# Flattening the chunk schedule of the first attention phase and the weight-load loop of the phase between the layers

A Trainium2 kernel in raw Bass, reviewed for correctness before it was run.

## The reference

~~~python
import numpy as np
import jax
import jax.numpy as jnp
def _softmax(x, axis=-1):
    return jax.nn.softmax(x, axis=axis)
def _gelu(x):
    return jax.nn.gelu(x, approximate=True)
def _silu(x):
    return jax.nn.silu(x)
def _sigmoid(x):
    return jax.nn.sigmoid(x)
def _layernorm(x, axis=-1, eps=1e-05):
    m = jnp.mean(x, axis=axis, keepdims=True)
    v = jnp.var(x, axis=axis, keepdims=True)
    return (x - m) / jnp.sqrt(v + eps)
def _scatter_add(tgt, idx, src, axis=0):
    return tgt.at[idx].add(src)
def _segment_sum(src, seg, n):
    return jax.ops.segment_sum(src, seg, n)
kernel_name = 'mk_prb_d2_jaxref_r4_c83c49'
def setup_inputs(seed: int=0):
    np.random.seed(seed)
    _w = jnp.asarray
    def _L0_attn_setup():
        import jax, jax.numpy as jnp
        import numpy as np
        DIM = 256
        MULT = 1
        HID = DIM * MULT
        C = 8.0
        key = jax.random.key(seed)
        k_x, k_wa, k_wx, k_lam = jax.random.split(key, 4)
        B, T = (8, 1024)
        x = jax.random.normal(k_x, (B, T, DIM), dtype=jnp.float32)
        std = DIM ** (-0.5)
        Wa = jax.random.normal(k_wa, (HID, DIM), dtype=jnp.float32) * std
        Wx = jax.random.normal(k_wx, (HID, DIM), dtype=jnp.float32) * std
        ba = jnp.zeros((HID,), dtype=jnp.float32)
        bx = jnp.zeros((HID,), dtype=jnp.float32)
        lo = float(np.log(0.9 / 0.1))
        hi = float(np.log(0.999 / 0.001))
        Lam = jax.random.uniform(k_lam, (HID,), dtype=jnp.float32, minval=lo, maxval=hi)
        return {'x': x, 'Wa': Wa, 'Wx': Wx, 'ba': ba, 'bx': bx, 'Lam': Lam}
    _L0_attn_in = _L0_attn_setup()
    def _L0_ffn_setup():
        import jax, jax.numpy as jnp
        import numpy as np
        N_HEAD, N_ACTIVE, D_MODEL, D_ATTN = (16, 4, 256, 64)
        key = jax.random.key(seed)
        ks = jax.random.split(key, 12)
        s = 0.02
        B, S = (2, 1024)
        return {'x': jax.random.normal(ks[0], (B, S, D_MODEL), dtype=jnp.float32), 'Wq': jax.random.normal(ks[1], (D_MODEL, N_HEAD * D_ATTN), dtype=jnp.float32) * s, 'bq': jnp.zeros((N_HEAD * D_ATTN,), dtype=jnp.float32), 'Wk': jax.random.normal(ks[2], (D_MODEL, N_HEAD * D_ATTN), dtype=jnp.float32) * s, 'bk': jnp.zeros((N_HEAD * D_ATTN,), dtype=jnp.float32), 'Wv': jax.random.normal(ks[3], (D_MODEL, N_HEAD * D_ATTN), dtype=jnp.float32) * s, 'bv': jnp.zeros((N_HEAD * D_ATTN,), dtype=jnp.float32), 'Wr': jax.random.normal(ks[4], (D_MODEL, N_HEAD), dtype=jnp.float32) * s, 'br': jnp.zeros((N_HEAD,), dtype=jnp.float32), 'Wo': jax.random.normal(ks[5], (N_ACTIVE * D_ATTN, D_MODEL), dtype=jnp.float32) * s, 'bo': jnp.zeros((D_MODEL,), dtype=jnp.float32)}
    _L0_ffn_in = _L0_ffn_setup()
    def _L1_attn_setup():
        import jax, jax.numpy as jnp
        import numpy as np
        D_MODEL = 256
        NUM_HEADS = 16
        D_HEAD = D_MODEL // NUM_HEADS
        NEG_BIG = 10000000000.0
        key = jax.random.key(seed)
        ks = jax.random.split(key, 9)
        d = D_MODEL
        scale = 1.0 / np.sqrt(d)
        inp = {'x': jax.random.normal(ks[0], (2, 512, d), dtype=jnp.float32), 'W_q': jax.random.normal(ks[1], (d, d), dtype=jnp.float32) * scale, 'b_q': jnp.zeros((d,), dtype=jnp.float32), 'W_k': jax.random.normal(ks[2], (d, d), dtype=jnp.float32) * scale, 'b_k': jnp.zeros((d,), dtype=jnp.float32), 'W_v': jax.random.normal(ks[3], (d, d), dtype=jnp.float32) * scale, 'b_v': jnp.zeros((d,), dtype=jnp.float32), 'W_o': jax.random.normal(ks[4], (d, d), dtype=jnp.float32) * scale, 'b_o': jnp.zeros((d,), dtype=jnp.float32)}
        return inp
    _L1_attn_in = _L1_attn_setup()
    def _L1_ffn_setup():
        import jax, jax.numpy as jnp
        import numpy as np
        DIM = 256
        def _reference_tuple_inner(x, W_r, W_k, W_v, mu_r, mu_k):
            B, T, C = x.shape
            x_prev = jnp.concatenate([jnp.zeros((B, 1, C), x.dtype), x[:, :-1, :]], axis=1)
            xr = mu_r * x + (1.0 - mu_r) * x_prev
            xk = mu_k * x + (1.0 - mu_k) * x_prev
            r = jax.nn.sigmoid(jnp.einsum('btc,dc->btd', xr, W_r))
            k = jnp.einsum('btc,dc->btd', xk, W_k)
            k_act = jnp.square(jax.nn.relu(k))
            out = r * jnp.einsum('btc,dc->btd', k_act, W_v)
            new_state = x[:, -1, :]
            return (out, new_state)
        key = jax.random.key(seed)
        ks = jax.random.split(key, 6)
        B, T, C = (8, 512, DIM)
        x = jax.random.normal(ks[0], (B, T, C), dtype=jnp.float32)
        s = 1.0 / np.sqrt(C)
        W_r = jax.random.uniform(ks[1], (C, C), jnp.float32, -s, s)
        W_k = jax.random.uniform(ks[2], (C, C), jnp.float32, -s, s)
        W_v = jax.random.uniform(ks[3], (C, C), jnp.float32, -s, s)
        mu_r = jax.random.uniform(ks[4], (C,), jnp.float32)
        mu_k = jax.random.uniform(ks[5], (C,), jnp.float32)
        return {'x': x, 'W_r': W_r, 'W_k': W_k, 'W_v': W_v, 'mu_r': mu_r, 'mu_k': mu_k}
    _L1_ffn_in = _L1_ffn_setup()
    _d = {'L0_attn_x': _L0_attn_in['x'], 'L0_attn_Wa': _L0_attn_in['Wa'], 'L0_attn_Wx': _L0_attn_in['Wx'], 'L0_attn_ba': _L0_attn_in['ba'], 'L0_attn_bx': _L0_attn_in['bx'], 'L0_attn_Lam': _L0_attn_in['Lam'], 'L0_ffn_Wq': _L0_ffn_in['Wq'], 'L0_ffn_bq': _L0_ffn_in['bq'], 'L0_ffn_Wk': _L0_ffn_in['Wk'], 'L0_ffn_bk': _L0_ffn_in['bk'], 'L0_ffn_Wv': _L0_ffn_in['Wv'], 'L0_ffn_bv': _L0_ffn_in['bv'], 'L0_ffn_Wr': _L0_ffn_in['Wr'], 'L0_ffn_br': _L0_ffn_in['br'], 'L0_ffn_Wo': _L0_ffn_in['Wo'], 'L0_ffn_bo': _L0_ffn_in['bo'], 'L1_attn_W_q': _L1_attn_in['W_q'], 'L1_attn_b_q': _L1_attn_in['b_q'], 'L1_attn_W_k': _L1_attn_in['W_k'], 'L1_attn_b_k': _L1_attn_in['b_k'], 'L1_attn_W_v': _L1_attn_in['W_v'], 'L1_attn_b_v': _L1_attn_in['b_v'], 'L1_attn_W_o': _L1_attn_in['W_o'], 'L1_attn_b_o': _L1_attn_in['b_o'], 'L1_ffn_W_r': _L1_ffn_in['W_r'], 'L1_ffn_W_k': _L1_ffn_in['W_k'], 'L1_ffn_W_v': _L1_ffn_in['W_v'], 'L1_ffn_mu_r': _L1_ffn_in['mu_r'], 'L1_ffn_mu_k': _L1_ffn_in['mu_k']}
    _x0 = _d['L0_attn_x']
    _d['L0_attn_x'] = jax.random.normal(jax.random.fold_in(jax.random.key(seed), 1), (4, 2048, 256), dtype=_x0.dtype)
    del _x0
    return _d
def reference(L0_attn_x, L0_attn_Wa, L0_attn_Wx, L0_attn_ba, L0_attn_bx, L0_attn_Lam, L0_ffn_Wq, L0_ffn_bq, L0_ffn_Wk, L0_ffn_bk, L0_ffn_Wv, L0_ffn_bv, L0_ffn_Wr, L0_ffn_br, L0_ffn_Wo, L0_ffn_bo, L1_attn_W_q, L1_attn_b_q, L1_attn_W_k, L1_attn_b_k, L1_attn_W_v, L1_attn_b_v, L1_attn_W_o, L1_attn_b_o, L1_ffn_W_r, L1_ffn_W_k, L1_ffn_W_v, L1_ffn_mu_r, L1_ffn_mu_k):
    def _L0_attn_ref(x, Wa, Wx, ba, bx, Lam):
        import jax, jax.numpy as jnp
        import numpy as np
        DIM = 256
        MULT = 1
        HID = DIM * MULT
        C = 8.0
        r = jax.nn.sigmoid(jnp.einsum('btd,dh->bth', x, Wa) + ba)
        i = jax.nn.sigmoid(jnp.einsum('btd,dh->bth', x, Wx) + bx)
        a = jax.nn.sigmoid(Lam)
        at = a * jnp.exp(-r * jnp.log(jnp.asarray(C, x.dtype)))
        bt = jnp.sqrt(1.0 - at * at) * (i * x)
        def combine(e1, e2):
            a1, b1 = e1
            a2, b2 = e2
            return (a2 * a1, a2 * b1 + b2)
        _, y = jax.lax.associative_scan(combine, (at, bt), axis=1)
        return y
    def _L0_ffn_ref(x, Wq, bq, Wk, bk, Wv, bv, Wr, br, Wo, bo):
        import jax, jax.numpy as jnp
        import numpy as np
        N_HEAD, N_ACTIVE, D_MODEL, D_ATTN = (16, 4, 256, 64)
        B, S, D = x.shape
        H, K, dh = (N_HEAD, N_ACTIVE, D_ATTN)
        dist = jax.nn.softmax(jnp.mean(x @ Wr + br, axis=1), axis=-1)
        top_vals, top_idx = jax.lax.top_k(dist, K)
        sparse = jnp.zeros_like(dist).at[jnp.arange(B)[:, None], top_idx].set(top_vals)
        gates_all = jax.nn.softmax(sparse, axis=1)
        g = jnp.take_along_axis(gates_all, top_idx, axis=1)[:, :, None, None]
        def proj(W, b):
            return (x @ W + b).reshape(B, S, H, dh).transpose(0, 2, 1, 3)
        Q, Kt, V = (proj(Wq, bq), proj(Wk, bk), proj(Wv, bv))
        idx = top_idx[:, :, None, None]
        Qk = jnp.take_along_axis(Q, idx, axis=1) * g
        Kk = jnp.take_along_axis(Kt, idx, axis=1) * g
        Vk = jnp.take_along_axis(V, idx, axis=1) * g
        scores = jnp.einsum('bksd,bktd->bkst', Qk, Kk) / jnp.sqrt(jnp.float32(dh))
        attn = jax.nn.softmax(scores, axis=-1)
        out = jnp.einsum('bkst,bktd->bksd', attn, Vk)
        out = out.transpose(0, 2, 1, 3).reshape(B, S, K * dh)
        return out @ Wo + bo
    def _L1_attn_ref(x, W_q, b_q, W_k, b_k, W_v, b_v, W_o, b_o):
        import jax, jax.numpy as jnp
        import numpy as np
        D_MODEL = 256
        NUM_HEADS = 16
        D_HEAD = D_MODEL // NUM_HEADS
        NEG_BIG = 10000000000.0
        B, S, d = x.shape
        H, Dh = (NUM_HEADS, D_HEAD)
        Q = x @ W_q + b_q
        K = x @ W_k + b_k
        V = x @ W_v + b_v
        Qh = Q.reshape(B, S, H, Dh).transpose(0, 2, 1, 3)
        Kh = K.reshape(B, S, H, Dh).transpose(0, 2, 1, 3)
        Vh = V.reshape(B, S, H, Dh).transpose(0, 2, 1, 3)
        scores = jnp.einsum('bhid,bhjd->bhij', Qh, Kh) / jnp.sqrt(jnp.asarray(Dh, dtype=x.dtype))
        causal = jnp.tril(jnp.ones((S, S), dtype=x.dtype))
        scores = scores * causal - NEG_BIG * (1.0 - causal)
        attn = jax.nn.softmax(scores, axis=-1)
        vals = jnp.einsum('bhij,bhjd->bhid', attn, Vh)
        vals = vals.transpose(0, 2, 1, 3).reshape(B, S, d)
        return vals @ W_o + b_o
    def _L1_ffn_ref(x, W_r, W_k, W_v, mu_r, mu_k):
        import jax, jax.numpy as jnp
        import numpy as np
        DIM = 256
        def _reference_tuple_inner(x, W_r, W_k, W_v, mu_r, mu_k):
            B, T, C = x.shape
            x_prev = jnp.concatenate([jnp.zeros((B, 1, C), x.dtype), x[:, :-1, :]], axis=1)
            xr = mu_r * x + (1.0 - mu_r) * x_prev
            xk = mu_k * x + (1.0 - mu_k) * x_prev
            r = jax.nn.sigmoid(jnp.einsum('btc,dc->btd', xr, W_r))
            k = jnp.einsum('btc,dc->btd', xk, W_k)
            k_act = jnp.square(jax.nn.relu(k))
            out = r * jnp.einsum('btc,dc->btd', k_act, W_v)
            new_state = x[:, -1, :]
            return (out, new_state)
        return _reference_tuple_inner(x, W_r, W_k, W_v, mu_r, mu_k)[0]
    x = L0_attn_x
    xn = _layernorm(x, axis=-1)
    x = x + _L0_attn_ref(xn, L0_attn_Wa, L0_attn_Wx, L0_attn_ba, L0_attn_bx, L0_attn_Lam) + _L0_ffn_ref(xn, L0_ffn_Wq, L0_ffn_bq, L0_ffn_Wk, L0_ffn_bk, L0_ffn_Wv, L0_ffn_bv, L0_ffn_Wr, L0_ffn_br, L0_ffn_Wo, L0_ffn_bo)
    xn = _layernorm(x, axis=-1)
    x = x + _L1_attn_ref(xn, L1_attn_W_q, L1_attn_b_q, L1_attn_W_k, L1_attn_b_k, L1_attn_W_v, L1_attn_b_v, L1_attn_W_o, L1_attn_b_o) + _L1_ffn_ref(xn, L1_ffn_W_r, L1_ffn_W_k, L1_ffn_W_v, L1_ffn_mu_r, L1_ffn_mu_k)
    return x
_drawn_inputs = setup_inputs
def setup_inputs(seed=0):
    import zlib
    import numpy as np
    out = dict(_drawn_inputs(seed))
    spreads = {'L0_attn_ba': (0.0, 0.8),
     'L0_attn_bx': (0.0, 0.573),
     'L0_ffn_bq': (0.0, 2.0),
     'L0_ffn_bk': (0.0, 2.0),
     'L0_ffn_bv': (0.0, 0.8),
     'L0_ffn_br': (0.0, 0.8),
     'L0_ffn_bo': (0.0, 0.1),
     'L1_attn_b_q': (0.0, 0.8),
     'L1_attn_b_k': (0.0, 2.0),
     'L1_attn_b_v': (0.0, 0.1),
     'L1_attn_b_o': (0.0, 0.1)}
    factors = {'L0_attn_Lam': 8.0,
     'L0_ffn_Wq': 64.0,
     'L0_ffn_Wk': 64.0,
     'L0_ffn_Wv': 57.193,
     'L0_ffn_Wr': 8.0,
     'L0_ffn_Wo': 8.0,
     'L1_ffn_W_r': 4.384,
     'L1_ffn_mu_r': 8.0}
    for name, (base, spread) in spreads.items():
        noise = np.random.default_rng([zlib.crc32(name.encode()), seed]).standard_normal(out[name].shape)
        drawn = base * np.exp(spread * noise) if base else spread * noise
        out[name] = jnp.asarray(drawn.astype(out[name].dtype))
    for name, factor in factors.items():
        out[name] = (out[name] * factor).astype(out[name].dtype)
    return out
~~~

## The kernel before

This version passed the check below.

Parts that the change does not touch are left out, as marked.

~~~python
from contextlib import ExitStack
import numpy as np
import concourse.bass as bass
from concourse import mybir
ALU = mybir.AluOpType
ACT = mybir.ActivationFunctionType
AX = mybir.AxisListType
F32 = mybir.dt.float32
F32R = mybir.dt.float32r
BF16 = mybir.dt.bfloat16
U32 = mybir.dt.uint32
P = 128
B, T, D = 4, 2048, 256
C = D // P
BLOCK = 512
S = BLOCK // P
QB = T // BLOCK
NBLK = B * QB
KT = T // P
H0, K0, DH0 = 16, 4, 64
H1, DH1 = 16, 16
G1 = 4
EPS = 1e-5
LN8 = float(np.log(np.float32(8.0)))
LOWEST = -3.0e38
# ... lines 26 to 36 left out
def pipelined(e, n, unroll, body, ahead=1, behind=1):
    last = n // unroll - 1
    def edge(current):
        def at(d):
            t = current + d
            return Step(t // unroll, t % unroll, unroll) if 0 <= t < n else None
        body(at)
    for t in range(-ahead, unroll + behind):
# ... lines 45 to 56 left out
def names(nc, ctx, phase):
    def sb(name, shape, dt=F32):
        return ctx.enter_context(nc.sbuf_tensor(f"{phase}_{name}", shape, dt))
    def pb(name, shape, dt=F32):
        return ctx.enter_context(nc.psum_tensor(f"{phase}_{name}", shape, dt))
    def sem(name, n=None):
        if n is None:
            return ctx.enter_context(nc.semaphore(f"{phase}_{name}"))
        return [ctx.enter_context(nc.semaphore(f"{phase}_{name}{i}")) for i in range(n)]
    return sb, pb, sem
def tokens_of(tile, t):
    return tile[:, :, t * BLOCK:(t + 1) * BLOCK] if isinstance(t, int) else tile[:, :, bass.ds(t * BLOCK, BLOCK)]
def at_step(view, index):
    return view[bass.ds(index, 1)].squeeze(0) if not isinstance(index, int) else view[index]
def constants(nc, ident, fold, upper):
    with ExitStack() as ctx:
# ... lines 73 to 91 left out
def recurrence(nc, x, Wa, Wx, ba, bx, Lam, xnT, yT, means, ident, passed):
    x_v = x.rearrange("b (q s p) d -> (b q) p s d", p=P, s=S)
    yT_v = yT.rearrange("(c p) (t n) -> t p c n", p=P, n=BLOCK)
    with ExitStack() as ctx:
# ... lines 96 to 111 left out
        block_sum, seq_sum = sb("block_sum", [P, C, QB]), sb("seq_sum", [P, C])
        weights_in = sem("weights_in")
        consts, prepared = sem("consts"), sem("prepared")
        x_in = sem("x_in", 2)
# ... lines 116 to 123 left out
        def _(e):
# ... lines 125 to 138 left out
            for w, v in ((wa, Wa), (wx, Wx)):
                e.dma_start(w[:], v.rearrange("(c p) h -> p c h", p=P)).then_inc(weights_in, 16)
            for w, v in ((bias_r, ba), (bias_i, bx), (lam, Lam)):
                e.dma_start(w[:], v.rearrange("(c p) -> p c", p=P), allow_slow_non_contiguous=True).then_inc(weights_in, 16)
            pipelined(e, NBLK, 4, body, ahead=3)
            for slot in range(2):
# ... lines 145 to 147 left out
        def _(e):
            e.memset(eps[:], EPS).then_inc(consts, 1)
            e.memset(quarter[:], 0.25).then_inc(consts, 1)
            e.wait_ge(weights_in, 16 * 5)
            e.tensor_scalar(bias_r[:], bias_r[:], 0.5, None, ALU.mult).then_inc(prepared, 1)
            e.tensor_scalar(bias_i[:], bias_i[:], 0.5, None, ALU.mult).then_inc(prepared, 1)
# ... lines 154 to 159 left out
            def body(at_):
                far, cur, prev = at_(2), at_(0), at_(-1)
                if far is not None:
                    s = far
                    e.wait_ge(x_in[s.slot], (s.turn + 1) * 16)
                    wait(e, normed, s.t * S)
# ... lines 166 to 171 left out
                if prev is not None:
# ... lines 173 to 176 left out
                    e.scalar_tensor_tensor(out=drive[:], in0=tanh_i[:, s.slot], scalar=1.0, in1=xt[:, s.slot],
                                           op0=ALU.add, op1=ALU.mult).then_inc(driven, 1)
                if far is not None:
                    s = far
                    e.wait_ge(deviation, s.t + 1)
                    e.reciprocal(inv[:], dev[:]).then_inc(inverse, 1)
# ... lines 183 to 187 left out
                if prev is not None:
# ... lines 189 to 195 left out
                    for c in range(C):
                        start = 0.0 if s.q == 0 else y[:, 1 - s.slot, c, BLOCK - 1:BLOCK]
                        e.tensor_tensor_scan(y[:, s.slot, c], at[:, s.slot, c], drive[:, c], start,
                                             ALU.mult, ALU.add).then_inc(scanned, 1)
# ... lines 200 to 216 left out
        def _(e):
            e.wait_ge(weights_in, 16 * 5)
            e.wait_ge(prepared, 2)
            e.activation(decay[:], lam[:], ACT.Exp, scale=-1.0).then_inc(prepared, 1)
# ... lines 221 to 224 left out
            def body(at_):
                far, nxt, cur, prev = at_(2), at_(1), at_(0), at_(-1)
                if far is not None:
                    e.wait_ge(stats, (far.t + 1) * 2 * S)
                    wait(e, inverse, far.t)
                    e.activation(dev[:], mv[:, :, 1], ACT.Sqrt, bias=eps[:, 0:1]).then_inc(deviation, 1)
                if prev is not None:
# ... lines 232 to 275 left out
        def _(e):
            e.wait_ge(weights_in, 16 * 5)
            def body(at_):
                nxt, cur = at_(1), at_(0)
# ... lines 280 to 299 left out
def route(nc, means, Wr, br, chosen, gates):
    with ExitStack() as ctx:
# ... lines 302 to 305 left out
        best, place = sb("best", [B, 8]), sb("place", [B, 8], U32)
        ex, rest, norm, gate = sb("ex", [B, K0]), sb("rest", [B, 1]), sb("norm", [B, 1]), sb("gate", [B, K0])
        lin = pb("lin", [B, BLOCK])
        loaded, projected, step, exp_done, stored = (sem("loaded"), sem("projected"), sem("step"),
# ... lines 310 to 326 left out
        def _(e):
# ... lines 328 to 330 left out
            e.activation(ex[:], best[:, 0:K0], ACT.Exp, bias=neg[:, 0:1], accum_out=norm[:]).then_inc(exp_done, 1)
            e.activation(rest[:], neg[:], ACT.Exp).then_inc(exp_done, 1)
        @block.vector
        def _(e):
# ... lines 335 to 350 left out
            e.wait_ge(exp_done, 3)
            link(e.tensor_scalar(rest[:], rest[:], float(H0 - K0), None, ALU.mult))
            link(e.tensor_tensor(norm[:], norm[:], rest[:], ALU.add))
            link(e.reciprocal(norm[:], norm[:]))
            link(e.tensor_scalar(gate[:], ex[:], norm[:, 0:1], None, ALU.mult))
def project0(nc, xnT, Wq, Wk, Wv, bq, bk, bv, chosen, qk_hi, qk_lo, v0, passed):
    hi_v, lo_v = (a.rearrange("r (b o u) d (q n) -> b q r (u d) o n", b=B, o=2, n=BLOCK) for a in (qk_hi, qk_lo))
    v0_v = v0.rearrange("b p (q s) e -> b q p s e", s=S)
    with ExitStack() as ctx:
# ... lines 360 to 376 left out
        STORES = 4 + 1
        LOADS = K0 * 6
        SPREAD = {1: (0, 1), 2: (2, 3)}
# ... lines 380 to 386 left out
        def _(e):
            e.dma_start(picks[:], chosen.rearrange("(o n) -> o n", o=1)).then_inc(picks_in, 16)
            e.wait_ge(picks_in, 16)
            def weights(b, ranks):
                wait(e, w_lo_ready, b * 3)
                wait(e, bias_ready, b * 2)
                for k in ranks:
                    h = e.value_load(picks[0:1, bass.ds(b * K0 + k, 1)], min_val=0, max_val=H0 - 1)
                    for n, v in enumerate((Wq, Wk, Wv)):
                        e.dma_start(stage[:, n, :, k * DH0:(k + 1) * DH0],
                                    at_step(v.rearrange("(c p) (h d) -> h p c d", p=P, d=DH0), h)).then_inc(staged, 16)
# ... lines 398 to 496 left out
def attend0(nc, qk_hi, qk_lo, v0, gates, o0, ident, fold, passed):
    units = B * K0
    n_blocks = units * QB
    RA = DH0 + DH0 // 2
    RING = 8
    BANKS, CBANKS = 3, 3
# ... lines 503 to 507 left out
    NV, NP = len(by_vector) - 1, len(by_pool) - 1
    def additions(tiles, x):
        return max(tiles.index(x), 1)
    with ExitStack() as ctx:
# ... lines 512 to 537 left out
        LOADS = 9
        block = ctx.enter_context(nc.Block())
        @block.sync
        def _(e):
            def load(s):
                wait(e, pv_done, (s.b - 1) * QB * KT)
                half, i = DH0 // 2, s.side
                h, l = at_step(hi_v, s.b), at_step(lo_v, s.b)
                for dst, src in ((ka[0:DH0, i], h[1]), (ka[DH0:RA, i], h[1, 0:half]), (qa[0:DH0, i], h[0]),
                                 (qa[DH0:RA, i], l[0, 0:half]), (qb[0:half, i], l[0, half:DH0]), (qb[half:RA, i], h[0]),
                                 (kb[0:half, i], h[1, half:DH0]), (kb[half:RA, i], l[1])):
                    e.dma_start(dst.bitcast(F32), src).then_inc(unit_in[i], 16)
                e.dma_start(v[:, i], at_step(at_step(v0_v, s.b // K0), s.b % K0)).then_inc(unit_in[i], 16)
            def body(at):
                first, mid, prev = at(4), at(1), at(-1)
                if first is not None and first.q == 0:
                    load(first)
                if mid is not None:
                    e.wait_ge(row_ready, mid.t + 1)
                    e.dma_start(qb[RA:RA + 1, mid.side, mid.q * BLOCK:(mid.q + 1) * BLOCK].bitcast(F32)
                                .rearrange("o (s p) -> o s p", s=S), row[:, mid.slot].bitcast(F32)).then_inc(row_in[mid.slot], 16)
                if prev is not None:
                    e.wait_ge(out_ready, prev.t + 1)
                    hold(e, passed)
                    e.dma_start(at_step(at_step(o0_v, prev.b // K0), prev.b % K0)[prev.q], out[:, prev.slot]).then_inc(out_stored[prev.slot], 16)
            e.dma_start(gate[:], gates.partition_broadcast(P)).then_inc(gates_in, 16)
            pipelined(e, n_blocks, 2 * QB, body, ahead=4)
            for slot in range(2):
                e.wait_ge(out_stored[slot], 16 * n_blocks // 2)
        before = [x - BANKS if x >= BANKS else max(y for y in range(KT) if y % BANKS == x) - KT for x in range(KT)]
        chunk_before = [x - CBANKS if x >= CBANKS else max(y for y in range(KT) if y % CBANKS == x) - KT for x in range(KT)]
        VALUES_AT = {4: (0, 2), 8: (2, 6), 12: (6, 10), KT - 1: (10, KT - 2)}
        beside = [1] * KT
        rest = KT - sum(beside)
        @block.tensor
        def _(e):
            e.wait_ge(consts, 2)
            def chunk(s, x):
                j, kc = x // QB, x % QB
                if x == 0:
                    e.wait_ge(unit_in[s.side], (s.uses + 1) * 16 * LOADS)
                wait(e, chunk_read, s.t * KT + chunk_before[x] + 1)
                e.matmul(chunk_ps[:, x % CBANKS], qa[:, s.side, s.q * BLOCK + j * P:s.q * BLOCK + (j + 1) * P],
                         ka[:, s.side, kc * BLOCK:(kc + 1) * BLOCK], start=True, stop=True).then_inc(chunk_ready, 1)
            def pv(s, x):
                if x == 0:
                    wait(e, u_ready, s.t)
                e.wait_ge(exp_done, s.t * KT + x + 1)
                half = slice(x % 2 * DH0, x % 2 * DH0 + DH0)
                e.matmul(pv_ps[half, :], v[:, s.side, x], probs[:, x % RING], start=(x < 2), stop=(x >= KT - 2))\
                    .then_inc(pv_done, 1)
            def finish(s, j, rows):
                if j == 0:
                    e.wait_ge(u_ready, s.t + 1)
                    e.wait_ge(summed, s.t + 1)
                    wait(e, out_ready, s.t)
                    e.wait_ge(row_ready, rows)
                e.matmul(fold_ps[:, j * DH0:(j + 1) * DH0], u[:, j * P:(j + 1) * P], fold, start=True, stop=True)
                e.matmul(fold_ps[:, S * DH0 + j:S * DH0 + j + 1], sums[:, s.slot, j * P:(j + 1) * P], ones[:],
                         start=True, stop=True).then_inc(folded, 1)
            def body(at):
                far, mid, cur, prev = at(2), at(1), at(0), at(-1)
                c = 0
                for x in range(KT):
                    if cur is not None:
                        if x == 0:
                            e.wait_ge(row_in[cur.slot], (cur.turn + 1) * 16)
                        wait(e, exp_done, cur.t * KT + before[x] + 1)
                        for half, (k_, q_) in enumerate(((ka, qa), (kb, qb))):
                            mm = e.matmul(score_ps[:, x % BANKS], k_[:, cur.side, x * P:(x + 1) * P],
                                          q_[:, cur.side, cur.q * BLOCK:(cur.q + 1) * BLOCK], start=(half == 0), stop=(half == 1))
                        mm.then_inc(scores_ready, 1)
                    if far is not None:
                        for _ in range(beside[x]):
                            chunk(far, c)
                            c += 1
                    if mid is not None and x == 1:
                        e.wait_ge(peaked, mid.t + 1)
                        wait(e, row_ready, mid.t)
                        wait(e, out_ready, mid.t - 2)
                        e.transpose(row_ps, peak[:], ident).then_inc(peak_turned, 1)
                    if cur is not None and x in VALUES_AT:
                        for y in range(*VALUES_AT[x]):
                            pv(cur, y)
                    if prev is not None and 4 <= x < 4 + S:
                        finish(prev, x - 4, n_blocks if mid is None else mid.t + 1)
                if far is not None:
                    for _ in range(rest):
                        chunk(far, c)
                        c += 1
                if cur is not None:
                    pv(cur, KT - 2)
                    pv(cur, KT - 1)
            pipelined(e, n_blocks, 2 * QB, body, ahead=2)
        @block.scalar
        def _(e):
            def body(at):
                s = at(0)
                if s is None:
                    return
                if s.q == 0:
                    e.wait_ge(staged, (s.b + 1) * 2)
                for x in range(KT):
                    e.wait_ge(scores_ready, s.t * KT + x + 1)
                    old, back = (s.t, x - RING) if x >= RING else (s.t - 1, x - RING + KT)
                    wait(e, pv_done, s.t * KT + x - RING + 1)
                    tiles, sem_, n = (by_vector, added_v, NV) if back in by_vector else (by_pool, added_p, NP)
                    wait(e, sem_, old * n + additions(tiles, back))
                    e.activation(probs[:, x % RING], score_ps[:, x % BANKS], ACT.Exp,
                                 scale=scale_u[:, s.side:s.side + 1]).then_inc(exp_done, 1)
                e.wait_ge(pv_done, (s.t + 1) * KT)
                wait(e, folded, s.t * S)
                e.activation(u[:], pv_ps[:], ACT.Copy).then_inc(u_ready, 1)
            pipelined(e, n_blocks, 2 * QB, body, ahead=0, behind=1)
        @block.gpsimd
        def _(e):
            def body(at):
                s = at(0)
                if s is None:
                    return
                for m in range(1, len(by_pool)):
                    x = by_pool[m]
                    e.wait_ge(exp_done, s.t * KT + x + 1)
                    if m == 1:
                        wait(e, summed, s.t)
                        a = probs[:, by_pool[0] % RING]
                    else:
                        e.wait_ge(added_p, s.t * NP + m - 1)
                        a = sum_p[:]
# ... lines 667 to 669 left out
        def _(e):
# ... lines 671 to 676 left out
            e.wait_ge(scaled, 2)
            def read(s, x):
                e.wait_ge(chunk_ready, s.t * KT + x + 1)
                if x == 0:
                    wait(e, peaked, s.t)
                e.tensor_reduce(part[:, x // QB, x % QB:x % QB + 1], chunk_ps[:, x % CBANKS], AX.X, ALU.max).then_inc(chunk_read, 1)
            def add(s, x):
                m = by_vector.index(x)
                if m == 0:
                    return
                e.wait_ge(exp_done, s.t * KT + x + 1)
                if m == 1:
                    wait(e, summed, s.t)
                    a = probs[:, by_vector[0] % RING]
                else:
                    e.wait_ge(added_v, s.t * NV + m - 1)
                    a = sum_v[:]
                e.tensor_tensor(sum_v[:], a, probs[:, x % RING], ALU.add).then_inc(added_v, 1)
            def total(s):
                e.wait_ge(added_p, (s.t + 1) * NP)
                e.wait_ge(added_v, (s.t + 1) * NV)
                wait(e, folded, (s.t - 1) * S)
                e.tensor_tensor(sums[:, s.slot], sum_v[:], sum_p[:], ALU.add).then_inc(summed, 1)
            def normalise(s):
                e.wait_ge(folded, (s.t + 1) * S)
                e.reciprocal(inv[:], fold_ps[:, S * DH0:S * DH0 + S]).then_inc(inverted, 1)
                e.wait_ge(inverted, s.t * 2 + 1)
                e.tensor_scalar(factor[:], inv[:], gate_u[:, s.side:s.side + 1], None, ALU.mult).then_inc(inverted, 1)
                e.wait_ge(inverted, s.t * 2 + 2)
                wait(e, out_stored[s.slot], s.turn * 16)
                e.tensor_tensor(out[:, s.slot], fold_ps[:, 0:S * DH0].rearrange("p (s d) -> p s d", s=S),
                                factor[:].unsqueeze(2).broadcast_to([P, S, DH0]), ALU.mult).then_inc(out_ready, 1)
            def body(at):
                far, mid, cur, prev = at(2), at(1), at(0), at(-1)
                c = 0
                if mid is not None and mid.q == 0:
                    wait(e, exp_done, (mid.b - 1) * QB * KT)
                    e.tensor_copy(scale_u[:, mid.side:mid.side + 1], scale[:, bass.ds(mid.b, 1)]).then_inc(staged, 1)
                    e.tensor_copy(gate_u[:, mid.side:mid.side + 1], gate[:, bass.ds(mid.b, 1)]).then_inc(staged, 1)
                for x in range(KT):
                    if far is not None:
                        for _ in range(beside[x]):
                            read(far, c)
                            c += 1
                    if mid is not None and x == 2:
                        e.wait_ge(peak_turned, mid.t + 1)
                        wait(e, row_in[mid.slot], mid.turn * 16)
                        e.tensor_copy(row[:, mid.slot], row_ps).then_inc(row_ready, 1)
                    if cur is not None and x - 3 in by_vector:
                        add(cur, x - 3)
                    if prev is not None and x == 1:
                        total(prev)
                    if prev is not None and x == 9:
                        normalise(prev)
                if far is not None:
                    for _ in range(rest):
                        read(far, c)
                        c += 1
                    e.wait_ge(chunk_read, (far.t + 1) * KT)
                    wait(e, peak_turned, far.t)
                    e.tensor_reduce(peak[:], part[:], AX.X, ALU.max, negate=True).then_inc(peaked, 1)
                if cur is not None:
                    for x in (KT - 3, KT - 2, KT - 1):
                        if x in by_vector:
                            add(cur, x)
            pipelined(e, n_blocks, 2 * QB, body, ahead=2)
def between(nc, x, o0, yT, W_o0, b_o0, Wq, Wk, Wv, bq, bk, bv, b_o1, W_r, W_k, W_v, mu_r, mu_k, ident, parts1, v1, base, passed):
    x_v = x.rearrange("b (q s p) d -> (b q) p s d", p=P, s=S)
    o0_v = o0.rearrange("(t s p) e -> t p s e", p=P, s=S)
    yT_v = yT.rearrange("(c p) (t n) -> t p c n", p=P, n=BLOCK)
    parts_v = parts1.rearrange("a r b (o p) (q n) -> b q a r p o n", p=P, n=BLOCK)
    v1_v = v1.rearrange("(b g) p (q s) e -> b q g p s e", b=B, s=S)
    base_v = base.rearrange("(t s p) d -> t p s d", p=P, s=S)
    HV = 2 * DH1
    with ExitStack() as ctx:
        sb, pb, sem = names(nc, ctx, "between")
        wo = sb("wo", [P, C, D])
        whole, w_hi, w_lo = sb("whole", [P, 3, C, D]), sb("w_hi", [P, 3, C, D], F32R), sb("w_lo", [P, 3, C, D], F32R)
        natural = sb("natural", [P, 3, C, D])
        turned_w = sb("turned_w", [P, 3, C, D])
        bias = sb("bias", [P, 4])
        mu, nu = sb("mu", [P, 2, C]), sb("nu", [P, 2, C])
        bo0, bo1, bias_v = sb("bo0", [P, D]), sb("bo1", [P, D]), sb("bias_v", [P, D])
        eps = sb("eps", [P, 1])
        xin, oin, yin = sb("xin", [P, 2, S, D]), sb("oin", [P, 2, S, D]), sb("yin", [P, 2, C, BLOCK])
        ot = sb("ot", [P, C, BLOCK])
        x_bias, x2, x2_bias = sb("x_bias", [P, S, D]), sb("x2", [P, S, D]), sb("x2_bias", [P, 2, S, D])
# ... lines 764 to 768 left out
        share = sb("share", [P, 2, C, BLOCK])
        mix = sb("mix", [P, 2, 2, C, BLOCK])
        parts = sb("parts", [P, 2, 3, 4, BLOCK], BF16)
        left = sb("left", [P, 4, BLOCK])
        relu, act = sb("relu", [P, C, BLOCK]), sb("act", [P, C, BLOCK])
        tanh_r = sb("tanh_r", [P, S, D])
        ff, total = sb("ff", [P, S, D]), sb("total", [P, S, D])
        vs = sb("vs", [P, 2, S, H1, HV])
        turn_ps, x2_ps = pb("turn_ps", [P, C, BLOCK]), pb("x2_ps", [P, S, D])
        even_ps, odd_ps = pb("even_ps", [P, 2, BLOCK]), pb("odd_ps", [P, 2, BLOCK])
        weights_in, prepared, w_turned, w_ready = sem("weights_in"), sem("prepared"), sem("w_turned"), sem("w_ready")
        x_in, o_in, y_in = sem("x_in", 2), sem("o_in", 2), sem("y_in", 2)
        w_hi_ready, w_lo_ready = sem("w_hi_ready"), sem("w_lo_ready")
        o_turned, ot_ready, x2_summed = sem("o_turned"), sem("ot_ready"), sem("x2_summed")
        xs_hi_ready, xs_lo_ready = sem("xs_hi_ready"), sem("xs_lo_ready")
        x_biased, x2_ready, x2_biased = sem("x_biased"), sem("x2_ready"), sem("x2_biased")
        stats, deviation, inverse, normed = sem("stats"), sem("deviation"), sem("inverse"), sem("normed")
        xn_turned, xs_ready, carried = sem("xn_turned"), sem("xs_ready"), sem("carried")
        shared, mixed = sem("shared"), sem("mixed")
        q_ready, k_ready, kf_ready, v_ready, r_ready, vf_ready = (sem(n) for n in (
            "q_ready", "k_ready", "kf_ready", "v_ready", "r_ready", "vf_ready"))
        part_h, rest_h, part_m, part_l = sem("part_h"), sem("rest_h"), sem("part_m"), sem("part_l")
        rectified, squared, squashed = sem("rectified"), sem("squared"), sem("squashed")
        vs_ready, gated, total_ready = sem("vs_ready"), sem("gated"), sem("total_ready")
        parts_out, vs_out, total_out = sem("parts_out", 2), sem("vs_out", 2), sem("total_out")
        WEIGHTS = 4 + 3 + 2 + 2 + 3
        block = ctx.enter_context(nc.Block())
        @block.sync
        def _(e):
            for w, v in ((wo, W_o0), (whole[:, 0], Wq), (whole[:, 1], Wk), (whole[:, 2], Wv)):
                e.dma_start(w[:] if w is wo else w, v.rearrange("(c p) h -> p c h", p=P)).then_inc(weights_in, 16)
            for n, v in enumerate((W_r, W_k, W_v)):
                e.dma_start(natural[:, n], v.rearrange("(o p) c -> p o c", p=P)).then_inc(weights_in, 16)
            for n, v in enumerate((bq, bk)):
                e.dma_start(bias[:, 2 * n:2 * n + 2], v.rearrange("(c p) -> p c", p=P), allow_slow_non_contiguous=True)\
                    .then_inc(weights_in, 16)
            for n, v in enumerate((mu_r, mu_k)):
                e.dma_start(mu[:, n], v.rearrange("(c p) -> p c", p=P), allow_slow_non_contiguous=True).then_inc(weights_in, 16)
            for w, v in ((bo0, b_o0), (bo1, b_o1), (bias_v, bv)):
                e.dma_start(w[:], v.partition_broadcast(P)).then_inc(weights_in, 16)
            def body(at):
                nxt, cur = at(2), at(0)
                if nxt is not None:
                    s = nxt
                    wait(e, x_biased, s.t - 1)
                    e.dma_start(xin[:, s.slot], at_step(x_v, s.t)).then_inc(x_in[s.slot], 16)
                    wait(e, o_turned, s.t - 1)
                    e.dma_start(oin[:, s.slot], at_step(o0_v, s.t)).then_inc(o_in[s.slot], 16)
                    wait(e, x2_summed, s.t - 1)
                    e.dma_start(yin[:, s.slot], at_step(yT_v, s.t)).then_inc(y_in[s.slot], 16)
                if cur is not None:
                    s = cur
                    e.wait_ge(part_m, (s.t + 1) * 4)
                    e.wait_ge(part_l, (s.t + 1) * 4)
                    for a in range(3):
                        for r in range(2):
                            e.dma_start(at_step(parts_v, s.b)[s.q, a, r], parts[:, s.slot, a, 2 * r:2 * r + 2])\
                                .then_inc(parts_out[s.slot], 16)
                    e.wait_ge(vs_ready, s.t + 1)
                    for g in range(H1 // G1):
# ... lines 829 to 838 left out
        def _(e):
            e.wait_ge(weights_in, 16 * WEIGHTS)
            for n in range(3):
                if n > 0:
# ... lines 843 to 878 left out
            def body(at):
# ... lines 880 to 895 left out
                if nxt is not None:
# ... lines 897 to 900 left out
                    for j in range(S):
                        for c in range(C):
                            e.matmul(x2_ps[:, j], ot[:, c, j * P:(j + 1) * P], wo[:, c], start=(c == 0), stop=False,
                                     skip_group_check=True)
                        for c in range(C):
# ... lines 906 to 932 left out
        def _(e):
# ... lines 934 to 936 left out
            for n in range(3):
                e.activation(w_hi[:, n], whole[:, n], ACT.Copy).then_inc(w_hi_ready, 1)
            e.wait_ge(prepared, 3)
            def body(at):
# ... lines 941 to 946 left out
                if cur is not None:
                    s, t = cur, cur.t
                    wait(e, parts_out[s.slot], s.turn * 16 * 6)
                    for o in range(4):
                        if o < 2:
                            e.wait_ge(q_ready, t * 2 + o + 1)
                        else:
                            e.wait_ge(k_ready, t * 2 + o - 1)
                        src = (even_ps, odd_ps)[o // 2][:, o % 2]
# ... lines 956 to 978 left out
        def _(e):
            e.memset(eps[:], EPS).then_inc(prepared, 1)
            e.memset(vs[:], 1.0).then_inc(prepared, 1)
            e.wait_ge(weights_in, 16 * WEIGHTS)
            def body(at):
                nxt, cur = at(1), at(0)
# ... lines 985 to 1012 left out
        def _(e):
            e.wait_ge(weights_in, 16 * WEIGHTS)
            e.tensor_scalar(nu[:], mu[:], -1.0, 1.0, ALU.mult, ALU.add).then_inc(prepared, 1)
            for n in range(3):
                e.wait_ge(w_hi_ready, n + 1)
                e.tensor_tensor(w_lo[:, n], whole[:, n], w_hi[:, n].bitcast(F32), ALU.subtract).then_inc(w_lo_ready, 1)
            e.wait_ge(prepared, 3)
            def split(s, o):
# ... lines 1021 to 1028 left out
            def body(at):
# ... lines 1030 to 1079 left out
                if nxt is not None:
# ... lines 1081 to 1083 left out
                    if s.q == 0:
                        e.memset(xs[:, s.slot, :, 0:1], 0.0).then_inc(carried, 1)
                    else:
                        e.wait_ge(xs_ready, s.t * C)
                        e.tensor_copy(xs[:, s.slot, :, 0:1], xs[:, 1 - s.slot, :, BLOCK:BLOCK + 1]).then_inc(carried, 1)
# ... lines 1089 to 1104 left out
def attend1(nc, parts1, v1, o1, ident, upper, passed):
    units = B * H1 // G1
    R = 6 * DH1
    Q_PARTS, K_PARTS = (0, 0, 1, 0, 2, 1), (0, 1, 0, 2, 0, 1)
    HV = 2 * DH1
    RING, BANKS, LEAD = 16, 3, 88
    CBANKS = 3
    GROUPS = [(q, kt) for q in range(QB) for kt in range(S * (q + 1))]
    NG = len(GROUPS)
    N = NG * G1
    LAST = [max(g for g in range(NG) if GROUPS[g][0] == q) for q in range(QB)]
    CHUNKS = [(q, j, h, kc) for q in range(QB) for j in range(S) for h in range(G1) for kc in range(q + 1)]
    assert len(CHUNKS) == N and NG % 2 == 0
    CHUNK_END = [(LAST[q] + 1) * G1 for q in range(QB)]
# ... lines 1119 to 1122 left out
    def chunk_at(x):
        return (0, x + LEAD) if x + LEAD < N else (1, x + LEAD - N)
    MASKED = [sum(1 for q, kt in GROUPS[:g + 1] if kt >= S * q) * G1 for g in range(NG)]
    def same_bank_before(x, banks):
        return x - banks if x >= banks else max(y for y in range(N) if y % banks == x) - N
    before, chunk_before = ([same_bank_before(x, banks) for x in range(N)] for banks in (BANKS, CBANKS))
    def turns_before(at, g, after, lag):
        t = [at(d).t - d for d in (-1, 0, 1) if at(d) is not None][0]
        ahead = sum(1 for x in range(g) for d, _ in after(x, lag) if d == 1)
        own = sum(1 for x in range(g) for d, _ in after(x, lag) if d == 0)
        behind = sum(1 for x in range(g, NG) for d, _ in after(x, lag) if d == -1)
        early = sum(1 for x in range(NG) for d, _ in after(x, lag) if d == 1)
        number = t * QB - behind + own + early + ahead
        return min(number, units * QB) if isinstance(number, int) else number
    parts_v = parts1.rearrange("a r b (g h d) n -> (b g) a r d h n", g=H1 // G1, h=G1)
    o1_v = o1.rearrange("(b q s p) (g e) -> b g q p s e", b=B, p=P, s=S, g=H1 // G1)
    with ExitStack() as ctx:
# ... lines 1140 to 1156 left out
        LOADS = 2 * 6 + 1
# ... lines 1158 to 1188 left out
        def _(e):
            e.wait_ge(consts, 1)
            def chunk(s, n):
                q, j, h, kc = CHUNKS[n]
                if n == 0:
                    e.wait_ge(unit_in[s.slot], (s.turn + 1) * 16 * LOADS)
                wait(e, chunk_read, s.t * N + chunk_before[n] + 1)
                width = BLOCK if kc < q else (j + 1) * P
                tile = q * BLOCK + j * P
                e.matmul(chunk_ps[:, n % CBANKS, 0:width], qs[0:R, s.slot, h, tile:tile + P],
# ... lines 1199 to 1211 left out
            def body(at):
                cur = at(0)
                for g in range(NG):
                    q, kt = GROUPS[g]
                    off = max(0, kt - S * q) * P
                    for what, h in (("score", 0), ("chunk", 0), ("score", 1), ("chunk", 1), ("score", 2), ("chunk", 2),
                                    ("score", 3), ("turn", 0), ("pv", 0), ("chunk", 3)):
                        x = g * G1 + h
                        if what == "score" and cur is not None:
# ... lines 1221 to 1223 left out
                            e.matmul(score_ps[:, x % BANKS, off:], ks[:, cur.slot, h, kt * P:(kt + 1) * P],
                                     qs[:, cur.slot, h, q * BLOCK + off:(q + 1) * BLOCK], start=True, stop=True)\
                                .then_inc(scores_ready, 1)
                        if what == "chunk":
                            d, n = chunk_at(x)
                            if at(d) is not None and (d == 1 or cur is not None):
                                chunk(at(d), n)
                        if what == "turn":
                            for d, q_ in after_maxima(g, 2):
# ... lines 1233 to 1293 left out
        def _(e):
            e.memset(ks[R:R + 1], 1.0).then_inc(consts, 1)
            def read(s, n):
                q, j, h, kc = CHUNKS[n]
                if j == 0 and h == 0 and kc == 0:
# ... lines 1299 to 1309 left out
            def body(at):
                cur = at(0)
                for g in range(NG):
# ... lines 1313 to 1329 left out
                    for h in range(G1):
                        d, n = chunk_at(g * G1 + h)
                        if at(d) is not None and (d == 1 or cur is not None):
                            read(at(d), n)
                    for d, q in after_maxima(g, 0):
                        s = at(d)
# ... lines 1336 to 1341 left out
def close(nc, o1, base, W_o, out, ident):
# ... lines 1343 to 1345 left out
    with ExitStack() as ctx:
        sb, pb, sem = names(nc, ctx, "close")
        wo = sb("wo", [P, C, D])
        oin, bin_ = sb("oin", [P, 4, S, D]), sb("bin", [P, 4, S, D])
        ot, total = sb("ot", [P, 2, C, BLOCK]), sb("total", [P, 2, S, D])
        turn_ps, y_ps = pb("turn_ps", [P, 2, C, BLOCK]), pb("y_ps", [P, 2, S, D])
        weights_in, block_in = sem("weights_in"), sem("block_in", 4)
        turned, ot_ready, projected, total_ready, stored = (sem("turned"), sem("ot_ready"), sem("projected"),
                                                            sem("total_ready"), sem("stored", 2))
        block = ctx.enter_context(nc.Block())
        @block.sync
        def _(e):
            e.dma_start(wo[:], W_o.rearrange("(c p) h -> p c h", p=P)).then_inc(weights_in, 16)
            def body(at):
                nxt, cur = at(3), at(0)
# ... lines 1361 to 1374 left out
        def _(e):
            e.wait_ge(weights_in, 16)
            def body(at):
                nxt, cur = at(1), at(0)
# ... lines 1379 to 1386 left out
                if cur is not None:
# ... lines 1388 to 1390 left out
                    for j in range(S):
                        for c in range(C):
                            mm = e.matmul(y_ps[:, s.slot, j], ot[:, s.slot, c, j * P:(j + 1) * P], wo[:, c],
                                          start=(c == 0), stop=(c == C - 1))
                    mm.then_inc(projected, 1)
# ... lines 1396 to 1417 left out
_INS = {
# ... lines 1419 to 1425 left out
def program(nc, out, x, Wa, Wx, ba, bx, Lam, Wq0, bq0, Wk0, bk0, Wv0, bv0, Wr0, br0, Wo0, bo0,
            Wq1, bq1, Wk1, bk1, Wv1, bv1, Wo1, bo1, W_r, W_k, W_v, mu_r, mu_k):
    def dram(name, shape, dt=F32):
        return nc.dram_tensor(name, shape, dt, kind="Internal").ap()
# ... lines 1430 to 1436 left out
    with ExitStack() as ctx:
# ... lines 1438 to 1442 left out
        with nc.sbuf_tensor("program_xnT", [P, C, B * T], F32) as xnT:
# ... lines 1444 to 1451 left out
def kernel(**inputs):
# ... lines 1453 to 1456 left out
    for name, short in _INS.items():
        a = np.ascontiguousarray(inputs[name])
        arrays[f"in_{name}"] = a
        args[short] = nc.dram_tensor(f"in_{name}", a.shape, mybir.dt.from_np(a.dtype), kind="ExternalInput").ap()
    out = nc.dram_tensor("out", (B, T, D), F32, kind="ExternalOutput").ap()
# ... lines 1462 to 1464 left out
~~~

## The change

The first attention phase spreads the sixteen row-maximum chunks of the block two steps ahead over the sixteen key tiles of the current block, one chunk per tile. The per-tile table `beside`, its remainder `rest` and the running counter `c` always described that one-to-one placement, so TensorE now calls `chunk(far, x)` and VectorE calls `read(far, x)` directly. In `between`, the weight list holds `wo[:]` itself, so the loop hands every destination to the DMA without a special case. Generated instructions and their order are meant to stay as they were.

~~~diff
--- before.py
+++ after.py
@@ -566,10 +566,8 @@
                 e.wait_ge(out_stored[slot], 16 * n_blocks // 2)
         before = [x - BANKS if x >= BANKS else max(y for y in range(KT) if y % BANKS == x) - KT for x in range(KT)]
         chunk_before = [x - CBANKS if x >= CBANKS else max(y for y in range(KT) if y % CBANKS == x) - KT for x in range(KT)]
         VALUES_AT = {4: (0, 2), 8: (2, 6), 12: (6, 10), KT - 1: (10, KT - 2)}
-        beside = [1] * KT
-        rest = KT - sum(beside)
         @block.tensor
         def _(e):
             e.wait_ge(consts, 2)
             def chunk(s, x):
@@ -596,9 +594,8 @@
                 e.matmul(fold_ps[:, S * DH0 + j:S * DH0 + j + 1], sums[:, s.slot, j * P:(j + 1) * P], ones[:],
                          start=True, stop=True).then_inc(folded, 1)
             def body(at):
                 far, mid, cur, prev = at(2), at(1), at(0), at(-1)
-                c = 0
                 for x in range(KT):
                     if cur is not None:
                         if x == 0:
                             e.wait_ge(row_in[cur.slot], (cur.turn + 1) * 16)
@@ -607,11 +604,9 @@
                             mm = e.matmul(score_ps[:, x % BANKS], k_[:, cur.side, x * P:(x + 1) * P],
                                           q_[:, cur.side, cur.q * BLOCK:(cur.q + 1) * BLOCK], start=(half == 0), stop=(half == 1))
                         mm.then_inc(scores_ready, 1)
                     if far is not None:
-                        for _ in range(beside[x]):
-                            chunk(far, c)
-                            c += 1
+                        chunk(far, x)
                     if mid is not None and x == 1:
                         e.wait_ge(peaked, mid.t + 1)
                         wait(e, row_ready, mid.t)
                         wait(e, out_ready, mid.t - 2)
@@ -620,12 +615,8 @@
                         for y in range(*VALUES_AT[x]):
                             pv(cur, y)
                     if prev is not None and 4 <= x < 4 + S:
                         finish(prev, x - 4, n_blocks if mid is None else mid.t + 1)
-                if far is not None:
-                    for _ in range(rest):
-                        chunk(far, c)
-                        c += 1
                 if cur is not None:
                     pv(cur, KT - 2)
                     pv(cur, KT - 1)
             pipelined(e, n_blocks, 2 * QB, body, ahead=2)
@@ -707,18 +698,15 @@
                 e.tensor_tensor(out[:, s.slot], fold_ps[:, 0:S * DH0].rearrange("p (s d) -> p s d", s=S),
                                 factor[:].unsqueeze(2).broadcast_to([P, S, DH0]), ALU.mult).then_inc(out_ready, 1)
             def body(at):
                 far, mid, cur, prev = at(2), at(1), at(0), at(-1)
-                c = 0
                 if mid is not None and mid.q == 0:
                     wait(e, exp_done, (mid.b - 1) * QB * KT)
                     e.tensor_copy(scale_u[:, mid.side:mid.side + 1], scale[:, bass.ds(mid.b, 1)]).then_inc(staged, 1)
                     e.tensor_copy(gate_u[:, mid.side:mid.side + 1], gate[:, bass.ds(mid.b, 1)]).then_inc(staged, 1)
                 for x in range(KT):
                     if far is not None:
-                        for _ in range(beside[x]):
-                            read(far, c)
-                            c += 1
+                        read(far, x)
                     if mid is not None and x == 2:
                         e.wait_ge(peak_turned, mid.t + 1)
                         wait(e, row_in[mid.slot], mid.turn * 16)
                         e.tensor_copy(row[:, mid.slot], row_ps).then_inc(row_ready, 1)
@@ -728,11 +716,8 @@
                         total(prev)
                     if prev is not None and x == 9:
                         normalise(prev)
                 if far is not None:
-                    for _ in range(rest):
-                        read(far, c)
-                        c += 1
                     e.wait_ge(chunk_read, (far.t + 1) * KT)
                     wait(e, peak_turned, far.t)
                     e.tensor_reduce(peak[:], part[:], AX.X, ALU.max, negate=True).then_inc(peaked, 1)
                 if cur is not None:
@@ -794,10 +779,10 @@
         WEIGHTS = 4 + 3 + 2 + 2 + 3
         block = ctx.enter_context(nc.Block())
         @block.sync
         def _(e):
-            for w, v in ((wo, W_o0), (whole[:, 0], Wq), (whole[:, 1], Wk), (whole[:, 2], Wv)):
-                e.dma_start(w[:] if w is wo else w, v.rearrange("(c p) h -> p c h", p=P)).then_inc(weights_in, 16)
+            for w, v in ((wo[:], W_o0), (whole[:, 0], Wq), (whole[:, 1], Wk), (whole[:, 2], Wv)):
+                e.dma_start(w, v.rearrange("(c p) h -> p c h", p=P)).then_inc(weights_in, 16)
             for n, v in enumerate((W_r, W_k, W_v)):
                 e.dma_start(natural[:, n], v.rearrange("(o p) c -> p o c", p=P)).then_inc(weights_in, 16)
             for n, v in enumerate((bq, bk)):
                 e.dma_start(bias[:, 2 * n:2 * n + 2], v.rearrange("(c p) -> p c", p=P), allow_slow_non_contiguous=True)\
~~~

## The check

The check is the build for the chip, then a run in the instruction-level simulator with its race detector on. The run must end, and the outputs must be finite and agree with the reference within bounds. The ways it can end:

A. it passes
B. a data race: two accesses to the same memory (SBUF, PSUM or DRAM) that nothing orders, a PSUM bank conflict among them
C. a semaphore race: a wait that different increments can meet, or an increment or clear that is not ordered with a wait and can change what the wait sees
D. deadlock or hang: instructions wait on each other for ever, whether the build finds the cycle, the simulator stops, or the run times out
E. NaN or inf turns up in an output or on the way
F. wrong values: finite, but they differ from the reference by more than the check allows
G. a read of memory that was never written or still holds another tile's data, or an access out of bounds
H. the build refuses the kernel: no space, an operand or instruction that the hardware rules do not allow, or a check of the builder such as low-precision accumulation
I. the chip stops the program with an error

## The review, before the run

The base version passed, so the main question is whether any emitted instruction, index or order differs. The waits around the edited calls are checked as well.

**Index equivalence.** `KT = T // P` is 16. The old `beside = [1] * KT` sums to 16, so `rest` was 0. At tile `x`, `c` had been incremented exactly `x` times, because `far is not None` is constant inside one `body` call. Hence `chunk(far, c)` was `chunk(far, x)`, and `read` likewise. Both trailing `for _ in range(rest)` loops emitted nothing.

**Leftover names.** No `beside`, `rest` or `c` remains in the shown code of `attend0`.
- The tables were defined after the sync block, so the setup lines left out earlier could not have read them directly.
- The three lines hidden at the end of the GpSimd block have room only for the add, the `pipelined` call and the next decorator.
- The six hidden lines that open the vector block come before `e.wait_ge(scaled, 2)` and have no reason to name the schedule.
- The `rest` in `route` is a separate SBUF tensor in another function.

**Shadowing.** `chunk` and `read` take `x` as a parameter. The inner loop over `VALUES_AT` uses `y`. The later `for x in (KT - 3, KT - 2, KT - 1)` starts after the main loop. Nothing changes `x` before the edited calls.

**`chunk_ps` banks.** TensorE writes bank `x % CBANKS` and VectorE reads it. The PSUM page of the Trainium skill says two engines on one bank and quadrant collide, so the order matters.
- Write after read: `wait(e, chunk_read, s.t * KT + chunk_before[x] + 1)`. For x=0 the previous user of bank 0 is chunk 15, so the wait is 16t. For x=1 it is chunk 13, giving 16t-2. For x=2 it is chunk 14, giving 16t-1. For x=3 it is chunk 0, giving 16t+1. All are exact.
- Read after write: `e.wait_ge(chunk_ready, s.t * KT + x + 1)`, with one increment per chunk. That is 16 per block and 1024 over 64 blocks on both sides.

**`part` and `peak`.** `read` at x=0 waits for `peaked` to reach t, so the earlier reduction has finished with `part`. The final reduction waits `chunk_read >= (far.t + 1) * KT`, which sixteen reads meet exactly. It also waits for `peak_turned` before it overwrites `peak`.

**Deadlock.** On TensorE the order at each x is scores, chunk, transpose at x=1, values, finish. On VectorE it is read, row copy at x=2, add, total or normalise. Both match the old emission.
- The row copy at x=2 needs the transpose issued at TensorE x=1, which lies behind chunks 0 and 1 only. VectorE has already read everything those chunks need.
- `normalise(prev)` at x=9 needs `finish`, issued at x=4 to 7. In between, chunk 8 needs only read 5.
- - For tiles 5, 8 and 11, the `exp` ring of 8 needs an add that VectorE issues three tiles after its tile, well before reuse.

**Prologue and epilogue.** When `cur` is None, chunks and reads still run for `far`. When `far` is None both engines skip them together.

**Weight loads in `between`.** The old expression applied `[:]` only when `w is wo`. The new tuple holds `wo[:]`, the same access pattern, and the other three entries were already sliced. Still 4 transfers here, and `WEIGHTS = 4 + 3 + 2 + 2 + 3` is 14, matching 14 DMAs of 16. The later loop over `bo0, bo1, bias_v` keeps its own `w[:]`.

**Shapes, dtypes, numerics.** No operand, dtype, start/stop flag or reduction order changed, so the values cannot move.

The place that deserves the least trust is a possible use of `beside` or `rest` in lines not shown. It would raise a NameError during the build, but the size and position of those gaps leave little room for it.

Chances: A 97%, B 0.5%, C 0.3%, D 0.5%, E 0.2%, F 0.5%, G 0.2%, H 0.7%, I 0.1%.

Forecast: A

## The result

The version passed the check.

## Which parts matter

Each of these was run through the same check:

- the change without its part at lines 570 to 571 (from `beside = [1] * KT`) of the kernel before: passed the check
- the change without its part at lines 600 to 600 (from `c = 0`) of the kernel before: passed the check

## Why

The change removes a schedule table that had only one possible reading. The result shows that the program with direct calls in its place passes the check.

**Index equality.** `KT = T // P` is 16, so `beside = [1] * KT` sums to 16 and `rest = KT - sum(beside)` is 0. `far` is fixed within one call of `body`, and `c` grew by one per tile. Before the call at tile `x`, `c` was therefore `x`, and `chunk(far, c)` was `chunk(far, x)`. `read(far, c)` follows by the same count. The two trailing loops over `range(rest)` emitted nothing, so removing them takes no instruction away.

**Banks of `chunk_ps`.** TensorE writes bank `x % CBANKS` and VectorE reduces from it.
- The write waits on `wait(e, chunk_read, s.t * KT + chunk_before[x] + 1)`. The targets are 16t, 16t-2 and 16t-1 for x = 0, 1, 2. They are 16t+x-2 for x = 3 to 15. Each is the count reached when the bank's previous user has been read.
- The read waits on `e.wait_ge(chunk_ready, s.t * KT + x + 1)`.
- These targets are exact only if both engines handle chunks 0 to 15 in ascending order, once each. Using the loop variable on both sides keeps that order.

**Reduction into `peak`.** `e.wait_ge(chunk_read, (far.t + 1) * KT)` needs sixteen reads per block. The sixteen calls of `read` supply them.

**Progress.** The position of each call relative to the transpose, the value matmuls and `finish` did not move. At the sync points the order holds:
- VectorE's row copy at x = 2 depends on a transpose that TensorE issues at x = 1, before chunk 2.
- `normalise(prev)` at x = 9 depends on `finish`, issued at x = 4 to 7.

**Weight loads.** `wo[:]` in the tuple is the access pattern that the old conditional produced. The other three entries were already sliced. The loop still makes 4 of the 14 transfers counted by `WEIGHTS`.

**Small slips that would have broken it (not run).**
- Dropping `c += 1` but keeping `chunk(far, c)` and `read(far, c)` would repeat chunk 0. Its wait on 16t would already be met, so nothing would make TensorE wait for the latest read before it rewrote bank 0. Only the first cell of `part` would be filled.
- Had `beside` summed to 15, removing only TensorE's `rest` loop would leave chunk 15 unissued. In that trip VectorE would stop at `read(far, 15)`, waiting for `chunk_ready` at 16t+16. TensorE would reach `chunk(far, 0)` of the next trip, later in code order. There it would wait for `chunk_read` at 16(t+1), which VectorE's stopped read would have supplied. Neither could go on.

**What the runs settle.** The full version passed. It also passed with the table lines kept, and with TensorE's `c = 0` kept. Those two runs show that the names they keep are harmless; they contain the direct calls and the `wo[:]` edit just as the full version does. No run isolates the direct calls or the `wo[:]` edit. No instruction listing is shown, so identity of the emitted programs rests on the count above. The pass shows that the result is acceptable, not that the two programs are identical.

## On a chip

Nothing shown was run on a chip, so timing and hardware behaviour stay open for both versions. The Trainium skill's PSUM page says that two engines meeting in one bank and quadrant raise an error rather than wait, so on a chip `chunk_ps` depends on the same `chunk_read` and `chunk_ready` waits, which the code leaves as they were.

## The review in hindsight

The forecast was right. The deciding step was the count in "Index equivalence": `KT` is 16, the ones sum to 16, `rest` is 0, and `c` equals `x` because `far` cannot change within one `body` call. That reduces the edit in the attention phase to a renaming of an index.

The review then tested what the renaming relies on. It worked out the four kinds of `chunk_before` target with numbers, and it checked that sixteen reads meet the wait before `peak`. It also compared the old `w is wo` expression with the new tuple, and counted the transfers against `WEIGHTS`.

It named a leftover use of `beside` or `rest` as the place of least trust. A removed name can fail in code far from the edit, so that was the proper residual doubt. The full version's pass closes it: it was built with both definitions gone from `attend0`, and a use reached in the build would have failed. No real flaw shows in the review.

## What to carry to other kernels

When a table-driven schedule is flattened, compute the table's sum and the counter's value at each call. Confirm that the remainder loop was empty before dropping it. Then check that producer and consumer engines still step through the same indices in the same order as before, because semaphore targets built from the index assume that order. Finally, look for other uses of every deleted name.
